# A change to a kernel

A Trainium2 kernel in raw Bass. Each change is traced through the code before it is run; then its result is given, and at the end why.

## The inputs

From the reference program:

~~~python
kernel_name = 'mk_macaron_d1_jaxref_r8_e65a92'
_drawn_inputs = setup_inputs
def setup_inputs(seed: int=0):
    np.random.seed(seed)
    _w = jnp.asarray
    def _L0_attn_setup():
        import jax, jax.numpy as jnp
        import numpy as np
        HEADS = 16
        def _split_heads(t, h):
            b, y, hd = t.shape
            d = hd // h
            return t.reshape(b, y, h, d).transpose(0, 2, 1, 3).reshape(b * h, y, d)
        def _merge_heads(t, b, h):
            bh, y, d = t.shape
            return t.reshape(b, h, y, d).transpose(0, 2, 1, 3).reshape(b, y, h * d)
        key = jax.random.key(seed)
        ks = jax.random.split(key, 5)
        B, S, D = (8, 512, 128)
        scale = 1.0 / np.sqrt(D)
        x = jax.random.normal(ks[0], (B, S, D), dtype=jnp.float32)
        Wq = jax.random.normal(ks[1], (D, D), dtype=jnp.float32) * scale
        Wk = jax.random.normal(ks[2], (D, D), dtype=jnp.float32) * scale
        Wv = jax.random.normal(ks[3], (D, D), dtype=jnp.float32) * scale
        Wo = jax.random.normal(ks[4], (D, D), dtype=jnp.float32) * scale
        return {'x': x, 'Wq': Wq, 'Wk': Wk, 'Wv': Wv, 'Wo': Wo}
    _L0_attn_in = _L0_attn_setup()
    def _L0_ffn_setup():
        import jax, jax.numpy as jnp
        import numpy as np
        B, S, H = (4, 256, 128)
        E, K = (8, 2)
        I_R, I_S = (4 * H, 8 * H)
        CAP_FACTOR = 1.25
        SCALE = 1.0
        key = jax.random.key(seed)
        ks = jax.random.split(key, 9)
        std = 0.02
        return {'x': jax.random.normal(ks[0], (B, S, H), jnp.float32), 'router_w': std * jax.random.normal(ks[1], (E, H), jnp.float32), 'rg': std * jax.random.normal(ks[2], (E, H, I_R), jnp.float32), 'ru': std * jax.random.normal(ks[3], (E, H, I_R), jnp.float32), 'rd': std * jax.random.normal(ks[4], (E, I_R, H), jnp.float32), 'sg': std * jax.random.normal(ks[5], (H, I_S), jnp.float32), 'su': std * jax.random.normal(ks[6], (H, I_S), jnp.float32), 'sd': std * jax.random.normal(ks[7], (I_S, H), jnp.float32)}
    _L0_ffn_in = _L0_ffn_setup()
    _d = {'L0_attn_x': _L0_attn_in['x'], 'L0_attn_Wq': _L0_attn_in['Wq'], 'L0_attn_Wk': _L0_attn_in['Wk'], 'L0_attn_Wv': _L0_attn_in['Wv'], 'L0_attn_Wo': _L0_attn_in['Wo'], 'L0_ffn_router_w': _L0_ffn_in['router_w'], 'L0_ffn_rg': _L0_ffn_in['rg'], 'L0_ffn_ru': _L0_ffn_in['ru'], 'L0_ffn_rd': _L0_ffn_in['rd'], 'L0_ffn_sg': _L0_ffn_in['sg'], 'L0_ffn_su': _L0_ffn_in['su'], 'L0_ffn_sd': _L0_ffn_in['sd']}
    _x0 = _d['L0_attn_x']
    _d['L0_attn_x'] = jax.random.normal(jax.random.fold_in(jax.random.key(seed), 1), (8, 256, 128), dtype=_x0.dtype)
    del _x0
    return _d
def setup_inputs(seed=0):
    import zlib
    import numpy as np
    out = dict(_drawn_inputs(seed))
    spreads = {}
    factors = {'L0_ffn_router_w': 8.0,
     'L0_ffn_rg': 8.0,
     'L0_ffn_ru': 8.0,
     'L0_ffn_rd': 8.0,
     'L0_ffn_sg': 3.635,
     'L0_ffn_su': 3.592,
     'L0_ffn_sd': 3.624}
    for name, (base, spread) in spreads.items():
        noise = np.random.default_rng([zlib.crc32(name.encode()), seed]).standard_normal(out[name].shape)
        drawn = base * np.exp(spread * noise) if base else spread * noise
        out[name] = jnp.asarray(drawn.astype(out[name].dtype))
    for name, factor in factors.items():
        out[name] = (out[name] * factor).astype(out[name].dtype)
    return out
~~~

## The kernel

This version passes the check below. Parts that the changes do not touch are left out, as marked.

~~~python
from contextlib import ExitStack
import concourse.bass as bass
from concourse import mybir
ALU = mybir.AluOpType
ACT = mybir.ActivationFunctionType
AX = mybir.AxisListType
F32 = mybir.dt.float32
F32R = mybir.dt.float32r
BF16 = mybir.dt.bfloat16
U32 = mybir.dt.uint32
P = 128
def macaron_block_kernel(nc, x, w_gate_up, w_down, w_attn, w_router, consts, out):
    T, H = x.shape
    LAYERS = 2
    E = w_router.shape[1]
    HT = w_down.shape[1] // P
    HT_EXPERT = 4 * H // P
    HT_SHARED = HT - E * HT_EXPERT
    CAP = max(int(1.25 * T / E), 1)
    TILES = T // P
    TPC = 4
    CHUNKS = TILES // TPC
    C = TPC * P
    SEQ = 2 * P
    BPC = C // SEQ
    HEAD = 8
    TOP = 2
    BLOCKS = [(j * P, min(P, CAP - j * P)) for j in range((CAP + P - 1) // P)]
    NB = len(BLOCKS)
    ROW = H + 4
    COL_ID, COL_E0, COL_W1, COL_DW = H, H + 1, H + 2, H + 3
    FAR = 4096
    LN_EPS = 1e-5
    RMS_EPS = 1.1920928955078125e-07
    SCALE = float(HEAD) ** -0.5
# ... lines 36 to 42 stand in the diff
    units, slots, first_slot, last_slot = [], [], {}, {}
    for l in range(LAYERS):
        for kind, i in order[l]:
            u = len(units)
            units.append((kind, l, i))
            tiles = HT_SHARED if kind == SHARED else HT_EXPERT
            base = 0 if kind == SHARED else HT_SHARED + i * HT_EXPERT
            first_slot[u] = len(slots)
            for k in range(tiles):
                slots.append((u, k, tiles, base + k, C if kind == SHARED else CAP))
            last_slot[u] = len(slots) - 1
# ... lines 54 to 88 stand in the diff
        def pb(name, shape):
            return ctx.enter_context(nc.psum_tensor(name, shape, F32))
        def sem(name):
            return ctx.enter_context(nc.semaphore(name))
        rows_dram = [nc.dram_tensor(f"rows_{l}", [E * CAP, ROW], F32, kind="Internal").ap() for l in range(LAYERS)]
        sums_dram = [nc.dram_tensor(f"sums_{l}", [T + P, H], F32, kind="Internal").ap() for l in range(LAYERS)]
        cst = sb("cst", [P, 3 * P])
        ident, block_mask = cst[:, 0:P], cst[:, P:2 * P]
# ... lines 97 to 107 stand in the diff
        wgu_hi = sb("wgu_hi", [P, HT * 2 * P], F32R)
        wgu_lo = sb("wgu_lo", [P, HT * 2 * P], F32R)
        wd = sb("wd", [P, HT * P])
        X = sb("X", [P, TILES, H])
        XN = sb("XN", [P, TILES, ROW])
        xT_hi = sb("xT_hi", [P, CHUNKS, C], F32R)
        xT_lo = sb("xT_lo", [P, CHUNKS, C], F32R)
        S = sb("S", [P, 2, C])
        Hd = sb("Hd", [P, H_RING, C])
        oT = sb("oT", [P, C])
        xg = sb("xg", [P, XG_RING, NB, ROW])
        xgT_hi = sb("xgT_hi", [P, 2, CAP], F32R)
        xgT_lo = sb("xgT_lo", [P, 2, CAP], F32R)
        wsl = sb("wsl", [P, XG_RING, NB])
        yw = sb("yw", [P, 2, NB, H])
        sums = sb("sums", [P, 2, TPC, H])
        NLN = (LAYERS + 1) * CHUNKS
# ... lines 125 to 132 stand in the diff
        choice = sb("choice", [P, 2, TOP, TPC, E])
        mask = sb("mask", [P, 2, TPC, E], BF16)
        seen = sb("seen", [P, 2, E], BF16)
        seen_c = sb("seen_c", [P, E])
        gap = sb("gap", [P, 2, TPC])
        tanh_gap = sb("tanh_gap", [P, 2, TPC])
        late = sb("late", [P, TPC, E])
        place = sb("place", [P, TPC, E])
# ... lines 141 to 160 stand in the diff
        psM = [pb(f"psM{i}", [P, C]) for i in range(2)]
        const_in = sem("const_in")
        x_in = [sem(f"x_in{c}") for c in range(CHUNKS)]
        attn_in = sem("attn_in")
        down_in = [sem(f"down_in{i}") for i in range(2)]
        raw_in = [sem(f"raw_in{i}") for i in range(RAW_RING)]
# ... lines 167 to 173 stand in the diff
        kq_read, attn_added = sem("kq_read"), sem("attn_added")
        dve_step, pool_step = sem("dve_step"), sem("pool_step")
        ln_stats, ln_pow, xn_done = sem("ln_stats"), sem("ln_pow"), sem("xn_done")
        an_stats, an_pow, xa_done = sem("an_stats"), sem("an_pow"), sem("xa_done")
        xT_turned, xT_hi_done, xT_lo_done = sem("xT_turned"), sem("xT_hi_done"), sem("xT_lo_done")
        logits_done, masks_done, gap_done, tanh_done = sem("logits_done"), sem("masks_done"), sem("gap_done"), sem("tanh_done")
        ranks_done, places_done = sem("ranks_done"), sem("places_done")
        dispatched = [sem(f"dispatched{l}") for l in range(LAYERS)]
        rows_in = [sem(f"rows_in{i}") for i in range(XG_RING)]
        xg_turned, xg_hi_done, xg_lo_done = sem("xg_turned"), sem("xg_hi_done"), sem("xg_lo_done")
        added = sem("added")
        sums_in = [sem(f"sums_in{i}") for i in range(2)]
        combined = sem("combined")
        xa_turned, xaT_done = sem("xa_turned"), sem("xaT_done")
        gram_ps, gram_sb, gq_ps, gq_sb, kq_ps = sem("gram_ps"), sem("gram_sb"), sem("gq_ps"), sem("gq_sb"), sem("kq_ps")
        zs_done, zt_done, zb_done = sem("zs_done"), sem("zt_done"), sem("zb_done")
        pv_ps, pv_sb, mix_ps, mix_sb, attn_ps = sem("pv_ps"), sem("pv_sb"), sem("mix_ps"), sem("mix_sb"), sem("attn_ps")
        stored = sem("stored")
        x_t = x.rearrange("(t p) h -> p t h", p=P)
        out_t = out.rearrange("(t p) h -> p t h", p=P)
        def tiles_of(c):
            return slice(c * TPC, (c + 1) * TPC)
        def gidx(l, e):
            return l * E + e
        def raw_ready(eng, p):
            eng.wait_ge(raw_in[p % RAW_RING], 16 * (p // RAW_RING + 1))
        block = ctx.enter_context(nc.Block())
        @block.sync
        def _(sp):
            def piece(p):
                if p >= RAW_RING:
# ... lines 205 to 237 stand in the diff
                        sp.wait_ge(added, 16 * NB * (g - XG_RING + 1))
                    full = CAP // P
                    sp.dma_start(xg[:, g % XG_RING, 0:full, :],
                                 rows_dram[l][e * CAP:e * CAP + full * P, :].rearrange("(j p) c -> p j c", p=P))\
                        .then_inc(rows_in[g % XG_RING], 16)
                    for r0, n in BLOCKS[full:]:
                        sp.dma_start(xg[0:n, g % XG_RING, full, :],
                                     rows_dram[l][e * CAP + r0:e * CAP + r0 + n, :]).then_inc(rows_in[g % XG_RING], 16)
                sp.wait_ge(added, 16 * NB * E * (l + 1))
# ... lines 247 to 258 left out
        def _(pe):
            reader = [None, None]
            def take(bank, *read):
                if reader[bank]:
                    pe.wait_ge(*reader[bank])
                reader[bank] = read
                return psM[bank]
# ... lines 266 to 287 left out
            def down(n):
                u, k, tiles, ht, N = slots[n]
                pe.wait_ge(hidden_done, n + 1)
                if k == 0 and u >= 2:
                    pe.wait_ge(out_copied, u - 1)
                if u == 0 and k == 0:
                    pe.wait_ge(down_in[0], 16)
                if units[u][0] == EXPERT and k == 0:
                    pe.wait_ge(down_in[1], 16)
                pe.matmul(psD[u % 2][:, 0:N], wd[:, ht * P:(ht + 1) * P], Hd[:, n % H_RING, 0:N],
                          start=(k == 0), stop=(k == tiles - 1)).then_inc(down_done, 1)
            def transpose(q):
                c = q % CHUNKS
                ps = take(0, xT_lo_done, q + 1)
                pe.wait_ge(xn_done, q + 1)
                for t in range(TPC):
                    mm = pe.transpose(ps[:, t * P:(t + 1) * P], XN[:, c * TPC + t, 0:H], ident)
                mm.then_inc(xT_turned, 1)
# ... lines 306 to 316 stand in the diff
                pe.wait_ge(masks_done, q + 1)
                ps = take(1, ranks_read, q + 1)
                m = mask[:, q % 2]
                mm = pe.matmul(ps[:, 0:TPC * E], tri[:], m.rearrange("p t e -> p (t e)"), start=True, stop=True)
                for d in range(1, TPC):
                    mm = pe.matmul(ps[:, d * E:TPC * E], ones[:], m[:, 0:TPC - d, :].rearrange("p t e -> p (t e)"),
# ... lines 323 to 326 left out
                mm.then_inc(ranks_done, 1)
# ... lines 328 to 334 left out
            def out_turn(u):
# ... lines 336 to 338 left out
                if kind == SHARED:
                    for t in range(TPC):
                        mm = pe.transpose(ps[:, t * P:(t + 1) * P], oT[:, t * P:(t + 1) * P], ident)
                else:
                    for j, (r0, n) in enumerate(BLOCKS):
                        mm = pe.transpose(ps[0:n, j * P:(j + 1) * P], oT[:, r0:r0 + n], ident)
                mm.then_inc(out_turned, 1)
            def a_turn(c):
                ps = take(0, xaT_done, c + 1)
                pe.wait_ge(xa_done, c + 1)
# ... lines 349 to 393 stand in the diff
            pe.wait_ge(const_in, 32)
            pe.wait_ge(bf_ready, 2)
# ... lines 396 to 410 stand in the diff
                if n >= 2:
                    act.wait_ge(hidden_done, n - 1)
                act.activation(S[:, n % 2, 0:N], psG[n % 2][:, 0:N], ACT.Silu).then_inc(silu_done, 1)
            def split(p):
                raw_ready(act, p)
                act.copy(wgu_hi[:, p * PIECE:(p + 1) * PIECE], raw[:, p % RAW_RING, :]).then_inc(hi_split, 1)
            def transpose(q):
                act.wait_ge(xT_turned, q + 1)
                act.copy(xT_hi[:, q % CHUNKS, :], psM[0][:]).then_inc(xT_hi_done, 1)
            def route(q):
                act.wait_ge(gap_done, q + 1)
                act.activation(tanh_gap[:, q % 2, :], gap[:, q % 2, :], ACT.Tanh, scale=0.5).then_inc(tanh_done, 1)
            def gathered(le):
                g = gidx(*le)
                act.wait_ge(xg_turned, g + 1)
                act.copy(xgT_hi[:, g % 2, :], psM[0][:, 0:CAP]).then_inc(xg_hi_done, 1)
            def out_copy(u):
                N = slots[last_slot[u]][4]
                act.wait_ge(down_done, last_slot[u] + 1)
                if u:
                    act.wait_ge(out_turned, u)
                act.copy(oT[:, 0:N], psD[u % 2][:, 0:N]).then_inc(out_copied, 1)
            def a_turn(c):
                act.wait_ge(xa_turned, c + 1)
# ... lines 435 to 465 stand in the diff
            def then(ins):
                steps[0] += 1
                ins.then_inc(dve_step, 1)
                dve.wait_ge(dve_step, steps[0])
            def hidden(n):
                N = slots[n][4]
                dve.wait_ge(silu_done, n + 1)
                if n >= H_RING:
                    dve.wait_ge(down_done, n - H_RING + 1)
                dve.tensor_tensor(Hd[:, n % H_RING, 0:N], S[:, n % 2, 0:N], psU[n % 2][:, 0:N], ALU.mult)\
                    .then_inc(hidden_done, 1)
            def split(p):
                dve.wait_ge(hi_split, p + 1)
                cols = slice(p * PIECE, (p + 1) * PIECE)
                dve.tensor_tensor(wgu_lo[:, cols], raw[:, p % RAW_RING, :], wgu_hi[:, cols].bitcast(F32), ALU.subtract)\
                    .then_inc(lo_split, 1)
            def stats(k, c, done):
                for t in range(TPC):
                    ins = dve.bn_stats(stat[:, k, t, :], X[:, c * TPC + t, :])
                then(ins)
# ... lines 486 to 509 stand in the diff
                dve.tensor_tensor(xT_lo[:, c, :], psM[0][:], xT_hi[:, c, :].bitcast(F32), ALU.subtract)\
                    .then_inc(xT_lo_done, 1)
            def route(q):
# ... lines 513 to 521 stand in the diff
                    ins = dve.max(top_v[:, r, t, :], logit[:, t, :])
                then(ins)
                dve.tensor_tensor(gap[:, r, :], top_v[:, r, :, 0], top_v[:, r, :, 1], ALU.subtract).then_inc(gap_done, 1)
                for t in range(TPC):
                    ins = dve.max_index(top_i[:, r, t, :], top_v[:, r, t, :], logit[:, t, :])
# ... lines 527 to 531 left out
                ins.then_inc(masks_done, 1)
# ... lines 533 to 567 left out
            def out_turn(u):
# ... lines 569 to 575 left out
                else:
# ... lines 577 to 582 left out
                    ins.then_inc(out_read, 1)
            def add_sums(k, c):
                dve.wait_ge(sums_in[k % 2], 16 * (k // 2 + 1))
                ins = dve.tensor_tensor(X[:, tiles_of(c), :], X[:, tiles_of(c), :], sums[:, k % 2], ALU.add)
                ins.then_inc(combined, 1)
                dve.wait_ge(combined, k + 1)
            def combine(c):
                add_sums(c, c)
# ... lines 591 to 624 stand in the diff
            def a_out(c):
                dve.wait_ge(attn_ps, c + 1)
                rows = X[:, tiles_of(c), :].rearrange("p t h -> p (t h)")
                ins = dve.tensor_tensor(rows, psM[0][:], rows, ALU.add)
# ... lines 629 to 649 stand in the diff
            def then(ins):
# ... lines 651 to 676 stand in the diff
                            out=rows_dram[l], out_offset=bass.IndirectOffsetOnAxis(ap=place_u[:, q, k, t:t + 1], axis=0),
                            in_=XN[:, c * TPC + t, :], in_offset=None, bounds_check=E * CAP - 1, oob_is_err=False,
                        ).then_inc(dispatched[l], 16)
# ... lines 680 to 685 stand in the diff
                    pool.indirect_dma_start(
                        out=sums_dram[l],
# ... lines 688 to 713 stand in the diff
def kernel(**inputs):
    import numpy as np
    import concourse.bacc as bacc
# ... lines 717 to 720 left out
    B, S, H = x.shape
    T = B * S
    E = a["L0_ffn_rg"].shape[0]
# ... lines 724 to 730 left out
    down = np.concatenate([hidden_first(a["L0_ffn_sd"]), hidden_first(a["L0_ffn_rd"])], axis=1)
# ... lines 732 to 748 left out
~~~

## The check

Each version is built for the chip and then run in the instruction-level simulator with its race detector on. The run must end, and the outputs must be finite and agree with the reference within bounds. A version can fail by a data race, a semaphore race, a deadlock, NaN or inf, wrong values, a read of memory that it has not written, or a refusal by the build. The simulator fills memory that was never written with NaN and refuses most reads of bytes that still belong to an earlier tile.

## Change 1, to the kernel above

~~~diff
--- before.py
+++ after.py
@@ -36,7 +36,7 @@
     HPP = 2
     PIECES = HT // HPP
     PIECE = HPP * 2 * P
-    RAW_RING, XG_RING, H_RING, XA_RING = 4, 3, 3, 3
+    RAW_RING, XG_RING, H_RING, XA_RING = 4, 6, 3, 3
     SHARED, EXPERT = "shared", "expert"
     order = [[(SHARED, 0), (SHARED, 1)] + [(EXPERT, e) for e in range(E)] + [(SHARED, 2), (SHARED, 3)],
              [(SHARED, 0), (SHARED, 1), (SHARED, 2)] + [(EXPERT, e) for e in range(E)] + [(SHARED, 3)]]
@@ -54,35 +54,38 @@
     unit_of = {v: u for u, v in enumerate(units)}
     NSLOT = len(slots)
     stages = {}
-    def at(slot, name, arg):
-        stages.setdefault(slot, []).append((name, arg))
-    for name in ("ln", "apply", "transpose"):
-        at(-1, name, 0)
-    for p in (0, 1):
-        at(-1, "split", p)
-    at(1, "split", 2)
-    at(3, "split", 3)
-    for slot, name, q in ((0, "route", 0), (0, "ln", 1), (0, "ln", 2), (1, "ln", 3), (1, "rank", 0),
-                          (1, "apply", 1), (1, "transpose", 1), (2, "route", 1), (2, "apply", 2),
-                          (3, "transpose", 2), (3, "rank", 1), (4, "route", 2), (4, "apply", 3),
-                          (5, "transpose", 3), (5, "rank", 2), (6, "route", 3), (7, "rank", 3)):
-        at(slot, name, q)
+    def at(half_slot, name, arg):
+        stages.setdefault(half_slot, []).append((name, arg))
+    for name, arg in (("ln", 0), ("ln", 1), ("apply", 0), ("ln", 2), ("transpose", 0), ("split", 0), ("split", 1)):
+        at(-1, name, arg)
+    for slot, half, name, arg in (
+            (0, 1, "route", 0), (0, 1, "apply", 1), (1, 0, "split", 2), (1, 1, "rank", 0), (1, 1, "transpose", 1),
+            (2, 1, "ln", 3), (2, 1, "apply", 2), (3, 0, "split", 3), (3, 1, "route", 1), (3, 1, "transpose", 2),
+            (4, 1, "rank", 1), (5, 1, "route", 2), (5, 1, "apply", 3), (6, 1, "rank", 2), (6, 1, "transpose", 3),
+            (8, 1, "route", 3), (9, 1, "rank", 3)):
+        at(2 * slot + half, name, arg)
     for p in range(4, PIECES):
-        at(p, "split", p)
+        at(2 * (p + 6) if p < 10 else 2 * (p + 5), "split", p)
     for u, (kind, l, i) in enumerate(units):
-        at(last_slot[u] + 2, "out_copy", u)
-        at(last_slot[u] + 3, "out_turn", u)
+        at(2 * (last_slot[u] + 2) + 1, "out_copy", u)
+        at(2 * (last_slot[u] + 3), "out_turn", u)
         if kind == EXPERT:
-            at(first_slot[u] - (1 if i == 0 else 2), "gathered", (l, i))
-    for c, s in enumerate((53, 54, 59, 67)):
-        for d, name in ((0, "combine"), (1, "a_apply"), (1, "a_turn"), (2, "a_gram"), (3, "a_gq"), (4, "a_kq"),
-                        (5, "a_soft"), (6, "a_pv"), (7, "a_mix"), (8, "a_out")):
-            at(s + d, name, c)
-        for d, name in ((8, "ln"), (9, "apply"), (9, "transpose"), (11, "route"), (12, "rank")):
-            at(s + d, name, CHUNKS + c)
+            at(2 * (first_slot[u] - (1 if i == 0 else 2)) + 1, "gathered", (l, i))
+    groups = ((0, 1), (2,), (3,))
+    for g, s in enumerate((108, 126, 134)):
+        for d, name in ((5, "a_gram"), (6, "a_gq"), (7, "a_kq"), (9, "a_soft"), (10, "a_pv"), (11, "a_mix")):
+            at(s + d + len(groups[g]) - 1, name, g)
+        for j, c in enumerate(groups[g]):
+            for d, name in ((0, "combine"), (3, "a_apply"), (4, "a_turn")):
+                at(s + d + j, name, c)
+            s2 = s + j + len(groups[g]) - 1
+            at(s2 + 12, "a_out", c)
+            for d, name in ((12, "ln"), (15, "apply"), (16, "transpose"), (20 + 2 * j, "route"), (22 + 2 * j, "rank")):
+                at(s2 + d, name, CHUNKS + c)
     for c, s in enumerate((125, 126, 127, 130)):
-        at(s, "finish", c)
-    LAST = max(stages)
+        at(2 * s + 1, "finish", c)
+    LAST = max(stages) // 2
+    group_of = {c: g for g, cs in enumerate(groups) for c in cs}
     with ExitStack() as ctx:
         def sb(name, shape, dt=F32):
             return ctx.enter_context(nc.sbuf_tensor(name, shape, dt))
@@ -97,11 +100,14 @@
         wa = sb("wa", [P, 4 * P])
         wqT, wkT, wv, woT = (wa[:, i * P:(i + 1) * P] for i in range(4))
         wr = sb("wr", [P, E])
+        wr_hi = sb("wr_hi", [P, E], F32R)
+        wr_lo = sb("wr_lo", [P, E], F32R)
         tri = sb("tri", [P, P], BF16)
         ones = sb("ones", [P, P], BF16)
         iota_e = sb("iota_e", [P, E])
         slot_base = sb("slot_base", [P, E])
-        mhalf = sb("mhalf", [P, 2, TPC])
+        mhalf = sb("mhalf", [P, TPC])
+        warm = sb("warm", [P, TPC])
         init_row = sb("init_row", [P, ROW])
         zeros = sb("zeros", [P, C])
         raw = sb("raw", [P, RAW_RING, PIECE])
@@ -125,8 +131,11 @@
         stat = sb("stat", [P, NLN, TPC, 6])
         mv = sb("mv", [P, NLN, TPC, 2])
         var_eps = sb("var_eps", [P, NLN, TPC])
-        pow_in = sb("pow_in", [P, NLN, 2, TPC])
-        pow_out = sb("pow_out", [P, NLN, 2, TPC])
+        rstd = sb("rstd", [P, NLN, TPC])
+        neg_mean = sb("neg_mean", [P, NLN, TPC])
+        shift = sb("shift", [P, NLN, TPC])
+        msq = sb("msq", [P, NLN, TPC])
+        rrms = sb("rrms", [P, LAYERS * CHUNKS, TPC])
         logit = sb("logit", [P, TPC, E])
         top_v = sb("top_v", [P, 2, TPC, 8])
         top_i = sb("top_i", [P, 2, TPC, 8], U32)
@@ -141,20 +150,21 @@
         picked = sb("picked", [P, TOP, TPC, E])
         place_f = sb("place_f", [P, TOP, TPC])
         place_u = sb("place_u", [P, LAYERS * CHUNKS, TOP, TPC], U32)
+        NBG = max(len(g) for g in groups) * BPC
         xaT = sb("xaT", [P, XA_RING, C])
-        gram = sb("gram", [P, 2, BPC, P])
-        gq = sb("gq", [P, 2, BPC, P])
-        kq = sb("kq", [P, BPC, P])
-        zc = sb("zc", [P, BPC, HEAD])
-        zmax = sb("zmax", [P, BPC])
-        zs = sb("zs", [P, 2, BPC, HEAD])
-        zt = sb("zt", [P, 2, BPC, HEAD])
-        znum = sb("znum", [P, BPC, HEAD])
-        zden = sb("zden", [P, BPC, HEAD])
-        zsum = sb("zsum", [P, BPC])
-        zb = sb("zb", [P, 2, BPC, P])
-        pv = sb("pv", [P, 2, BPC, P])
-        mix = sb("mix", [P, 2, BPC, P])
+        gram = sb("gram", [P, NBG, P])
+        gq = sb("gq", [P, NBG, P])
+        kq = sb("kq", [P, NBG, P])
+        zc = sb("zc", [P, NBG, HEAD])
+        zmax = sb("zmax", [P, NBG])
+        zs = sb("zs", [P, NBG, HEAD])
+        zt = sb("zt", [P, NBG, HEAD])
+        znum = sb("znum", [P, NBG, HEAD])
+        zden = sb("zden", [P, NBG, HEAD])
+        zsum = sb("zsum", [P, NBG])
+        zb = sb("zb", [P, NBG, P])
+        pv = sb("pv", [P, NBG, P])
+        mix = sb("mix", [P, NBG, P])
         psG = [pb(f"psG{i}", [P, C]) for i in range(2)]
         psU = [pb(f"psU{i}", [P, C]) for i in range(2)]
         psD = [pb(f"psD{i}", [P, C]) for i in range(2)]
@@ -167,7 +177,10 @@
         hi_split, lo_split = sem("hi_split"), sem("lo_split")
         bf_ready = sem("bf_ready")
         pool_const, dve_const = sem("pool_const"), sem("dve_const")
-        init_done = sem("init_done")
+        rows_init = [sem(f"rows_init{l}") for l in range(LAYERS)]
+        sums_init = [sem(f"sums_init{l}") for l in range(LAYERS)]
+        wr_hi_done, wr_done = sem("wr_hi_done"), sem("wr_done")
+        rms_pow = sem("rms_pow")
         gu_done, silu_done, hidden_done, down_done = sem("gu_done"), sem("silu_done"), sem("hidden_done"), sem("down_done")
         out_copied, out_turned = sem("out_copied"), sem("out_turned")
         out_read, logits_read, ranks_read = sem("out_read"), sem("logits_read"), sem("ranks_read")
@@ -205,33 +218,44 @@
                     sp.wait_ge(lo_split, p - RAW_RING + 1)
                 sp.dma_start(raw[:, p % RAW_RING, :], w_gate_up[:, p * PIECE:(p + 1) * PIECE])\
                     .then_inc(raw_in[p % RAW_RING], 16)
-            sp.dma_start(X[:, tiles_of(0), :], x_t[:, tiles_of(0), :]).then_inc(x_in[0], 16)
-            piece(0)
-            sp.dma_start(X[:, tiles_of(1), :], x_t[:, tiles_of(1), :]).then_inc(x_in[1], 16)
-            sp.dma_start(X[:, tiles_of(2), :], x_t[:, tiles_of(2), :]).then_inc(x_in[2], 16)
-            piece(1)
-            sp.dma_start(wd[:, 0:HT_SHARED * P], w_down[:, 0:HT_SHARED * P]).then_inc(down_in[0], 16)
-            sp.dma_start(X[:, tiles_of(3), :], x_t[:, tiles_of(3), :]).then_inc(x_in[3], 16)
-            piece(2)
-            sp.wait_ge(pool_const, 2)
-            sp.wait_ge(dve_const, 1)
-            for l in range(LAYERS):
+            def load_x(c):
+                sp.dma_start(X[:, tiles_of(c), :], x_t[:, tiles_of(c), :]).then_inc(x_in[c], 16)
+            def init_rows(l):
                 sp.dma_start(rows_dram[l].rearrange("(i p) c -> p i c", p=P),
-                             init_row[:].unsqueeze(1).to_broadcast([P, E * CAP // P, ROW])).then_inc(init_done, 16)
-            piece(3)
-            for l in range(LAYERS):
+                             init_row[:].unsqueeze(1).to_broadcast([P, E * CAP // P, ROW])).then_inc(rows_init[l], 16)
+            def init_sums(l):
                 for c in range(CHUNKS):
                     sp.dma_start(sums_dram[l][c * C:(c + 1) * C, :].rearrange("(p t) h -> p (t h)", p=P), zeros[:])\
-                        .then_inc(init_done, 16)
-                sp.dma_start(sums_dram[l][T:T + P, :], zeros[:, 0:H]).then_inc(init_done, 16)
+                        .then_inc(sums_init[l], 16)
+                sp.dma_start(sums_dram[l][T:T + P, :], zeros[:, 0:H]).then_inc(sums_init[l], 16)
+            load_x(0)
+            piece(0)
+            load_x(1)
+            piece(1)
+            load_x(2)
+            sp.dma_start(wd[:, 0:HT_SHARED * P], w_down[:, 0:HT_SHARED * P]).then_inc(down_in[0], 16)
+            load_x(3)
+            piece(2)
+            piece(3)
+            sp.wait_ge(pool_const, 2)
+            init_rows(0)
+            for p in range(4, 8):
+                piece(p)
+            sp.dma_start(wd[:, HT_SHARED * P:], w_down[:, HT_SHARED * P:]).then_inc(down_in[1], 16)
+            sp.wait_ge(dve_const, 1)
+            init_sums(0)
+            for p in range(8, 12):
+                piece(p)
             sp.dma_start(wa[:], w_attn).then_inc(attn_in, 16)
-            piece(4)
-            sp.dma_start(wd[:, HT_SHARED * P:], w_down[:, HT_SHARED * P:]).then_inc(down_in[1], 16)
-            for p in range(5, PIECES):
+            for p in range(12, PIECES - 4):
                 piece(p)
+            init_rows(1)
+            init_sums(1)
             for l in range(LAYERS):
                 for e in range(E):
                     g = gidx(l, e)
+                    if l == 0 and 2 * e >= 2 and PIECES - 5 + e < PIECES:
+                        piece(PIECES - 5 + e)
                     if e == 0:
                         sp.wait_ge(dispatched[l], 16 * TOP * TILES)
                     if g >= XG_RING:
@@ -306,11 +330,13 @@
             def route(q):
                 c = q % CHUNKS
                 pe.wait_ge(xT_lo_done, q + 1)
+                if q == 0:
+                    pe.wait_ge(wr_done, 1)
                 ps = take(1, logits_read, q + 1)
                 for t in range(TPC):
-                    for part, buf in enumerate((xT_hi, xT_lo)):
-                        mm = pe.matmul(ps[:, t * E:(t + 1) * E], buf[:, c, t * P:(t + 1) * P].bitcast(F32), wr[:],
-                                       start=(part == 0), stop=(part == 1))
+                    o = slice(t * P, (t + 1) * P)
+                    for j, (xs, ws) in enumerate(((xT_hi, wr_hi), (xT_hi, wr_lo), (xT_lo, wr_hi))):
+                        mm = pe.matmul(ps[:, t * E:(t + 1) * E], xs[:, c, o], ws[:], start=(j == 0), stop=(j == 2))
                 mm.then_inc(logits_done, 1)
             def rank(q):
                 c = q % CHUNKS
@@ -349,45 +375,47 @@
                 for t in range(TPC):
                     mm = pe.transpose(ps[:, t * P:(t + 1) * P], XN[:, c * TPC + t, 0:H], ident)
                 mm.then_inc(xa_turned, 1)
-            def a_gram(c):
-                ps = take(1, gram_sb, c + 1)
+            def a_gram(g):
+                ps = take(1, gram_sb, g + 1)
                 tpb = TPC // BPC
-                for b in range(BPC):
+                for b in range(len(groups[g]) * BPC):
                     for t in range(tpb):
-                        rows = XN[:, c * TPC + b * tpb + t, 0:H]
+                        rows = XN[:, groups[g][0] * TPC + b * tpb + t, 0:H]
                         mm = pe.matmul(ps[:, b * P:(b + 1) * P], rows, rows, start=(t == 0), stop=(t == tpb - 1))
                 mm.then_inc(gram_ps, 1)
-            def a_gq(c):
-                ps = take(0, gq_sb, c + 1)
-                pe.wait_ge(gram_sb, c + 1)
-                if c == 0:
+            def a_gq(g):
+                ps = take(0, gq_sb, g + 1)
+                pe.wait_ge(gram_sb, g + 1)
+                if g == 0:
                     pe.wait_ge(attn_in, 16)
-                for b in range(BPC):
-                    mm = pe.matmul(ps[:, b * P:(b + 1) * P], gram[:, c % 2, b, :], wqT, start=True, stop=True)
+                for b in range(len(groups[g]) * BPC):
+                    mm = pe.matmul(ps[:, b * P:(b + 1) * P], gram[:, b, :], wqT, start=True, stop=True)
                 mm.then_inc(gq_ps, 1)
-            def a_kq(c):
-                ps = take(1, kq_read, c + 1)
-                pe.wait_ge(gq_sb, c + 1)
-                pe.matmul(ps[:, 0:BPC * P], wkT, gq[:, c % 2].rearrange("p b q -> p (b q)"), start=True, stop=True)\
+            def a_kq(g):
+                ps = take(1, kq_read, g + 1)
+                pe.wait_ge(gq_sb, g + 1)
+                nb = len(groups[g]) * BPC
+                pe.matmul(ps[:, 0:nb * P], wkT, gq[:, 0:nb].rearrange("p b q -> p (b q)"), start=True, stop=True)\
                     .then_inc(kq_ps, 1)
-            def a_pv(c):
-                ps = take(0, pv_sb, c + 1)
-                pe.wait_ge(zb_done, c + 1)
-                for b in range(BPC):
-                    mm = pe.matmul(ps[:, b * P:(b + 1) * P], zb[:, c % 2, b, :], wv, start=True, stop=True)
+            def a_pv(g):
+                ps = take(0, pv_sb, g + 1)
+                pe.wait_ge(zb_done, g + 1)
+                for b in range(len(groups[g]) * BPC):
+                    mm = pe.matmul(ps[:, b * P:(b + 1) * P], zb[:, b, :], wv, start=True, stop=True)
                 mm.then_inc(pv_ps, 1)
-            def a_mix(c):
-                ps = take(1, mix_sb, c + 1)
-                pe.wait_ge(pv_sb, c + 1)
-                for b in range(BPC):
-                    mm = pe.matmul(ps[:, b * P:(b + 1) * P], pv[:, c % 2, b, :], woT, start=True, stop=True)
+            def a_mix(g):
+                ps = take(1, mix_sb, g + 1)
+                pe.wait_ge(pv_sb, g + 1)
+                for b in range(len(groups[g]) * BPC):
+                    mm = pe.matmul(ps[:, b * P:(b + 1) * P], pv[:, b, :], woT, start=True, stop=True)
                 mm.then_inc(mix_ps, 1)
             def a_out(c):
                 ps = take(0, attn_added, c + 1)
-                pe.wait_ge(mix_sb, c + 1)
+                pe.wait_ge(mix_sb, group_of[c] + 1)
+                b0 = (c - groups[group_of[c]][0]) * BPC
                 for t in range(TPC):
                     mm = pe.matmul(ps[:, t * P:(t + 1) * P], xaT[:, c % XA_RING, t * P:(t + 1) * P],
-                                   mix[:, c % 2, t * BPC // TPC, :], start=True, stop=True)
+                                   mix[:, b0 + t * BPC // TPC, :], start=True, stop=True)
                 mm.then_inc(attn_ps, 1)
             do = dict(transpose=transpose, route=route, rank=rank, gathered=gathered, out_turn=out_turn,
                       a_turn=a_turn, a_gram=a_gram, a_gq=a_gq, a_kq=a_kq, a_pv=a_pv, a_mix=a_mix, a_out=a_out)
@@ -396,15 +424,37 @@
             for n in range(-1, LAST + 1):
                 if 0 <= n < NSLOT:
                     gate_up(n)
-                if 2 <= n < NSLOT + 2:
-                    down(n - 2)
-                for name, arg in stages.get(n, ()):
-                    if name in do:
-                        do[name](arg)
+                for half in range(2):
+                    if half == 1 and 2 <= n < NSLOT + 2:
+                        down(n - 2)
+                    for name, arg in stages.get(2 * n + half, ()):
+                        if name in do:
+                            do[name](arg)
         @block.scalar
         def _(act):
             act.dma_start(cst[:], consts).then_inc(const_in, 16)
             act.dma_start(wr[:], w_router).then_inc(const_in, 16)
+            act.wait_ge(pool_const, 1)
+            act.activation(warm[:], mhalf[:], ACT.Silu)
+            act.wait_ge(const_in, 32)
+            act.copy(wr_hi[:], wr[:]).then_inc(wr_hi_done, 1)
+            def normalise(k, c, done):
+                for t in range(TPC):
+                    ins = act.activation(XN[:, c * TPC + t, 0:H], X[:, c * TPC + t, :], ACT.Identity,
+                                         bias=shift[:, k, t:t + 1], scale=rstd[:, k, t:t + 1])
+                ins.then_inc(done, 1)
+            def apply(q):
+                if q == 0:
+                    return
+                act.wait_ge(ln_pow, q + 1)
+                if q >= CHUNKS:
+                    act.wait_ge(gram_ps, group_of[q - CHUNKS] + 1)
+                normalise(q, q % CHUNKS, xn_done)
+            def a_apply(c):
+                act.wait_ge(an_pow, c + 1)
+                if c == 0:
+                    act.wait_ge(dispatched[0], 16 * TOP * TILES)
+                normalise(LAYERS * CHUNKS + c, c, xa_done)
             def silu(n):
                 N = slots[n][4]
                 act.wait_ge(gu_done, n + 1)
@@ -435,31 +485,37 @@
                 if c >= XA_RING:
                     act.wait_ge(attn_ps, c - XA_RING + 1)
                 act.copy(xaT[:, c % XA_RING, :], psM[0][:]).then_inc(xaT_done, 1)
-            def small(c, ps_done, bank, dst, done, used):
-                act.wait_ge(ps_done, c + 1)
-                if c >= 2:
-                    act.wait_ge(used, c - 1)
-                act.copy(dst[:, c % 2].rearrange("p b q -> p (b q)"), psM[bank][:, 0:BPC * P])\
-                    .then_inc(done, 1)
-            def a_gram(c):
-                small(c, gram_ps, 1, gram, gram_sb, gq_ps)
-            def a_gq(c):
-                small(c, gq_ps, 0, gq, gq_sb, kq_ps)
-            def a_soft(c):
-                act.wait_ge(zs_done, c + 1)
-                act.activation(zt[:, c % 2], zs[:, c % 2], ACT.Tanh, scale=0.5 * SCALE).then_inc(zt_done, 1)
-            def a_pv(c):
-                small(c, pv_ps, 0, pv, pv_sb, mix_ps)
-            def a_mix(c):
-                small(c, mix_ps, 1, mix, mix_sb, attn_ps)
-            do = dict(split=split, transpose=transpose, route=route, gathered=gathered, out_copy=out_copy, a_turn=a_turn,
+            def small(g, ps_done, bank, dst, done, used):
+                act.wait_ge(ps_done, g + 1)
+                if g >= 1:
+                    act.wait_ge(used, g)
+                nb = len(groups[g]) * BPC
+                act.copy(dst[:, 0:nb].rearrange("p b q -> p (b q)"), psM[bank][:, 0:nb * P]).then_inc(done, 1)
+            def a_gram(g):
+                small(g, gram_ps, 1, gram, gram_sb, gq_ps)
+            def a_gq(g):
+                small(g, gq_ps, 0, gq, gq_sb, kq_ps)
+            def a_soft(g):
+                act.wait_ge(zs_done, g + 1)
+                nb = len(groups[g]) * BPC
+                act.activation(zt[:, 0:nb], zs[:, 0:nb], ACT.Tanh, scale=0.5 * SCALE).then_inc(zt_done, 1)
+            def a_pv(g):
+                small(g, pv_ps, 0, pv, pv_sb, mix_ps)
+            def a_mix(g):
+                act.wait_ge(mix_ps, g + 1)
+                if g >= 1:
+                    act.wait_ge(attn_ps, groups[g][0])
+                small(g, mix_ps, 1, mix, mix_sb, mix_ps)
+            do = dict(split=split, apply=apply, a_apply=a_apply, transpose=transpose, route=route, gathered=gathered, out_copy=out_copy,
+                      a_turn=a_turn,
                       a_gram=a_gram, a_gq=a_gq, a_soft=a_soft, a_pv=a_pv, a_mix=a_mix)
             for n in range(-1, LAST + 1):
-                if 0 <= n < NSLOT:
-                    silu(n)
-                for name, arg in stages.get(n, ()):
-                    if name in do:
-                        do[name](arg)
+                for half in range(2):
+                    if half == 1 and 0 <= n < NSLOT:
+                        silu(n)
+                    for name, arg in stages.get(2 * n + half, ()):
+                        if name in do:
+                            do[name](arg)
         @block.vector
         def _(dve):
             steps = [0]
@@ -486,24 +542,20 @@
                 for t in range(TPC):
                     ins = dve.bn_aggr(mv[:, k, t, :], stat[:, k, t, :])
                 then(ins)
-                then(dve.tensor_scalar(pow_in[:, k, 0, :], mv[:, k, :, 1], LN_EPS, None, ALU.add))
-                then(dve.reciprocal(var_eps[:, k, :], pow_in[:, k, 0, :]))
-                then(dve.tensor_tensor(var_eps[:, k, :], var_eps[:, k, :], mv[:, k, :, 1], ALU.mult))
-                dve.tensor_scalar(pow_in[:, k, 1, :], var_eps[:, k, :], RMS_EPS, None, ALU.add).then_inc(done, 1)
-            def normalise(k, c, done):
-                for t in range(TPC):
-                    ins = dve.tensor_scalar(XN[:, c * TPC + t, 0:H], X[:, c * TPC + t, :], mv[:, k, t, 0:1],
-                                            pow_out[:, k, 0, t:t + 1], ALU.subtract, ALU.mult)
-                ins.then_inc(done, 1)
+                dve.tensor_scalar(neg_mean[:, k, :], mv[:, k, :, 0], -1.0, None, ALU.mult)
+                dve.tensor_scalar(var_eps[:, k, :], mv[:, k, :, 1], LN_EPS, None, ALU.add).then_inc(done, 1)
             def ln(q):
                 if q < CHUNKS:
                     dve.wait_ge(x_in[q], 16)
                 stats(q, q % CHUNKS, ln_stats)
             def apply(q):
+                if q:
+                    return
                 dve.wait_ge(ln_pow, q + 1)
-                if q >= CHUNKS:
-                    dve.wait_ge(gram_ps, q - CHUNKS + 1)
-                normalise(q, q % CHUNKS, xn_done)
+                for t in range(TPC):
+                    ins = dve.tensor_scalar(XN[:, t, 0:H], X[:, t, :], mv[:, q, t, 0:1], rstd[:, q, t:t + 1],
+                                            ALU.subtract, ALU.mult)
+                ins.then_inc(xn_done, 1)
             def transpose(q):
                 dve.wait_ge(xT_hi_done, q + 1)
                 c = q % CHUNKS
@@ -513,9 +565,10 @@
                 r = q % 2
                 if q >= 2:
                     dve.wait_ge(ranks_done, q - 1)
+                dve.wait_ge(rms_pow, q + 1)
                 dve.wait_ge(logits_done, q + 1)
                 ins = dve.tensor_tensor(logit[:], psM[1][:, 0:TPC * E].rearrange("p (t e) -> p t e", e=E),
-                                        pow_out[:, q, 1, :].unsqueeze(2).to_broadcast([P, TPC, E]), ALU.mult)
+                                        rrms[:, q, :].unsqueeze(2).to_broadcast([P, TPC, E]), ALU.mult)
                 ins.then_inc(logits_read, 1)
                 dve.wait_ge(logits_read, q + 1)
                 for t in range(TPC):
@@ -591,34 +644,32 @@
                 stats(LAYERS * CHUNKS + c, c, an_stats)
             def finish(c):
                 add_sums(CHUNKS + c, c)
-            def a_apply(c):
-                dve.wait_ge(an_pow, c + 1)
-                if c == 0:
-                    dve.wait_ge(dispatched[0], 16 * TOP * TILES)
-                normalise(LAYERS * CHUNKS + c, c, xa_done)
-            def a_kq(c):
-                dve.wait_ge(kq_ps, c + 1)
-                ins = dve.tensor_tensor(kq[:], psM[1][:, 0:BPC * P].rearrange("p (b q) -> p b q", b=BPC),
-                                        block_mask.unsqueeze(1).to_broadcast([P, BPC, P]), ALU.mult)
+            def a_kq(g):
+                nb = len(groups[g]) * BPC
+                dve.wait_ge(kq_ps, g + 1)
+                ins = dve.tensor_tensor(kq[:, 0:nb], psM[1][:, 0:nb * P].rearrange("p (b q) -> p b q", b=nb),
+                                        block_mask.unsqueeze(1).to_broadcast([P, nb, P]), ALU.mult)
                 ins.then_inc(kq_read, 1)
-                dve.wait_ge(kq_read, c + 1)
-                then(dve.tensor_reduce(zc[:], kq[:].rearrange("p b (g j) -> p b j g", j=HEAD), AX.X, ALU.add))
-                then(dve.tensor_reduce(zmax[:], zc[:], AX.X, ALU.max))
-                dve.tensor_tensor(zs[:, c % 2], zc[:], zmax[:].unsqueeze(2).to_broadcast([P, BPC, HEAD]), ALU.subtract)\
-                    .then_inc(zs_done, 1)
-            def a_soft(c):
-                dve.wait_ge(zt_done, c + 1)
-                dve.tensor_scalar(znum[:], zt[:, c % 2], 1.0, None, ALU.add)
-                then(dve.tensor_scalar(zden[:], zt[:, c % 2], -1.0, 1.0, ALU.mult, ALU.add))
-                then(dve.reciprocal(zden[:], zden[:]))
-                then(dve.tensor_tensor(znum[:], znum[:], zden[:], ALU.mult))
-                then(dve.tensor_reduce(zsum[:], znum[:], AX.X, ALU.add))
-                then(dve.reciprocal(zsum[:], zsum[:]))
-                then(dve.tensor_tensor(znum[:], znum[:], zsum[:].unsqueeze(2).to_broadcast([P, BPC, HEAD]), ALU.mult))
-                if c >= 2:
-                    dve.wait_ge(pv_ps, c - 1)
-                for b in range(BPC):
-                    ins = dve.tensor_tensor(zb[:, c % 2, b, :].rearrange("p (g j) -> p g j", j=HEAD),
+                dve.wait_ge(kq_read, g + 1)
+                then(dve.tensor_reduce(zc[:, 0:nb], kq[:, 0:nb].rearrange("p b (g j) -> p b j g", j=HEAD), AX.X, ALU.add))
+                then(dve.tensor_reduce(zmax[:, 0:nb], zc[:, 0:nb], AX.X, ALU.max))
+                dve.tensor_tensor(zs[:, 0:nb], zc[:, 0:nb], zmax[:, 0:nb].unsqueeze(2).to_broadcast([P, nb, HEAD]),
+                                  ALU.subtract).then_inc(zs_done, 1)
+            def a_soft(g):
+                nb = len(groups[g]) * BPC
+                num, den, total = znum[:, 0:nb], zden[:, 0:nb], zsum[:, 0:nb]
+                dve.wait_ge(zt_done, g + 1)
+                dve.tensor_scalar(num, zt[:, 0:nb], 1.0, None, ALU.add)
+                then(dve.tensor_scalar(den, zt[:, 0:nb], -1.0, 1.0, ALU.mult, ALU.add))
+                then(dve.reciprocal(den, den))
+                then(dve.tensor_tensor(num, num, den, ALU.mult))
+                then(dve.tensor_reduce(total, num, AX.X, ALU.add))
+                then(dve.reciprocal(total, total))
+                then(dve.tensor_tensor(num, num, total.unsqueeze(2).to_broadcast([P, nb, HEAD]), ALU.mult))
+                if g >= 1:
+                    dve.wait_ge(pv_ps, g)
+                for b in range(nb):
+                    ins = dve.tensor_tensor(zb[:, b, :].rearrange("p (g j) -> p g j", j=HEAD),
                                             block_mask.rearrange("p (g j) -> p g j", j=HEAD),
                                             znum[:, b, :].unsqueeze(1).to_broadcast([P, P // HEAD, HEAD]), ALU.mult)
                 ins.then_inc(zb_done, 1)
@@ -629,21 +680,25 @@
                 ins.then_inc(attn_added, 1)
                 dve.wait_ge(attn_added, c + 1)
             do = dict(split=split, ln=ln, apply=apply, transpose=transpose, route=route, rank=rank, gathered=gathered,
-                      out_turn=out_turn, combine=combine, finish=finish, a_apply=a_apply, a_kq=a_kq, a_soft=a_soft,
+                      out_turn=out_turn, combine=combine, finish=finish, a_kq=a_kq, a_soft=a_soft,
                       a_out=a_out)
-            dve.memset(zeros[:], 0.0)
-            dve.memset(xg[:], 0.0).then_inc(dve_const, 1)
-            dve.wait_ge(dve_const, 1)
-            dve.wait_ge(const_in, 32)
-            dve.tensor_copy(tri[:], cst[:, 2 * P:3 * P]).then_inc(bf_ready, 1)
-            dve.memset(ones[:], 1.0).then_inc(bf_ready, 1)
-            dve.wait_ge(pool_const, 2)
+            def start():
+                dve.wait_ge(const_in, 32)
+                dve.tensor_copy(tri[:], cst[:, 2 * P:3 * P]).then_inc(bf_ready, 1)
+                dve.memset(ones[:], 1.0).then_inc(bf_ready, 1)
+                dve.wait_ge(wr_hi_done, 1)
+                dve.tensor_tensor(wr_lo[:], wr[:], wr_hi[:].bitcast(F32), ALU.subtract).then_inc(wr_done, 1)
+                dve.memset(zeros[:], 0.0).then_inc(dve_const, 1)
+                dve.wait_ge(pool_const, 3)
             for n in range(-1, LAST + 1):
-                if 0 <= n < NSLOT:
-                    hidden(n)
-                for name, arg in stages.get(n, ()):
-                    if name in do:
-                        do[name](arg)
+                for half in range(2):
+                    if half == 1 and 0 <= n < NSLOT:
+                        hidden(n)
+                    for name, arg in stages.get(2 * n + half, ()):
+                        if name in do:
+                            do[name](arg)
+                        if (name, arg) == ("ln", 1):
+                            start()
         @block.gpsimd
         def _(pool):
             steps = [0]
@@ -651,26 +706,36 @@
                 steps[0] += 1
                 ins.then_inc(pool_step, 1)
                 pool.wait_ge(pool_step, steps[0])
-            then(pool.memset(mhalf[:], -0.5))
+            pool.memset(mhalf[:], -0.5).then_inc(pool_const, 1)
             then(pool.memset(init_row[:], 0.0))
             pool.iota(init_row[:, COL_ID:COL_ID + 1].bitcast(U32), pattern=[[0, 1]], base=T, channel_multiplier=1)\
                 .then_inc(pool_const, 1)
             then(pool.iota(XN[:, :, COL_ID].bitcast(U32), pattern=[[P, TILES]], base=0, channel_multiplier=1))
             then(pool.iota(iota_e[:], pattern=[[1, E]], base=0, channel_multiplier=0, allow_small_or_imprecise_dtypes=True))
             then(pool.iota(slot_base[:], pattern=[[CAP, E]], base=0, channel_multiplier=0, allow_small_or_imprecise_dtypes=True))
-            pool.memset(wsl[:], 0.0).then_inc(pool_const, 1)
-            def powers(k, ready, need, done):
-                pool.wait_ge(ready, need)
-                pool.tensor_tensor(pow_out[:, k], pow_in[:, k], mhalf[:], ALU.pow).then_inc(done, 1)
+            then(pool.memset(wsl[:], 0.0))
+            pool.memset(xg[:], 0.0).then_inc(pool_const, 1)
+            pool.wait_ge(pool_const, 3)
+            def rsqrt_var(k, done):
+                ins = pool.tensor_tensor(rstd[:, k], var_eps[:, k], mhalf[:], ALU.pow)
+                then(ins)
+                pool.tensor_tensor(shift[:, k], neg_mean[:, k], rstd[:, k], ALU.mult).then_inc(done, 1)
             def ffn_pow(q):
-                powers(q, ln_stats, q + 1, ln_pow)
+                pool.wait_ge(ln_stats, q + 1)
+                rsqrt_var(q, ln_pow)
+            def ffn_rms(q):
+                then(pool.tensor_tensor(msq[:, q], rstd[:, q], rstd[:, q], ALU.mult))
+                then(pool.tensor_tensor(msq[:, q], msq[:, q], mv[:, q, :, 1], ALU.mult))
+                then(pool.tensor_scalar(msq[:, q], msq[:, q], RMS_EPS, None, ALU.add))
+                pool.tensor_tensor(rrms[:, q], msq[:, q], mhalf[:], ALU.pow).then_inc(rms_pow, 1)
             def attn_pow(c):
-                powers(LAYERS * CHUNKS + c, an_stats, c + 1, an_pow)
+                pool.wait_ge(an_stats, c + 1)
+                rsqrt_var(LAYERS * CHUNKS + c, an_pow)
             def dispatch(q, tiles=range(TPC)):
                 l, c = q // CHUNKS, q % CHUNKS
                 pool.wait_ge(places_done, q + 1)
-                if q == 0:
-                    pool.wait_ge(init_done, 16 * LAYERS * (CHUNKS + 2))
+                if c == 0:
+                    pool.wait_ge(rows_init[l], 16)
                 for t in tiles:
                     for k in range(TOP):
                         pool.indirect_dma_start(
@@ -680,6 +745,8 @@
             def add_outputs(l, e):
                 g = gidx(l, e)
                 pool.wait_ge(out_read, unit_of[(EXPERT, l, e)] + 1)
+                if e == 0:
+                    pool.wait_ge(sums_init[l], 16 * (CHUNKS + 1))
                 if g:
                     pool.wait_ge(added, 16 * NB * g)
                 for j, (r0, n) in enumerate(BLOCKS):
@@ -688,26 +755,38 @@
                         out_offset=bass.IndirectOffsetOnAxis(ap=xg[0:n, g % XG_RING, j, COL_ID:COL_ID + 1].bitcast(U32), axis=0),
                         in_=yw[0:n, g % 2, j, :], in_offset=None, compute_op=ALU.add,
                     ).then_inc(added, 16)
-            half = range(TPC // 2), range(TPC // 2, TPC)
-            for q in range(CHUNKS):
-                ffn_pow(q)
-            for q in range(CHUNKS):
-                dispatch(q)
+            ffn_pow(0)
+            ffn_pow(1)
+            ffn_rms(0)
+            ffn_pow(2)
+            ffn_rms(1)
+            ffn_pow(3)
+            dispatch(0)
+            ffn_rms(2)
+            dispatch(1)
+            ffn_rms(3)
+            dispatch(2)
+            dispatch(3)
             for e in range(E):
                 add_outputs(0, e)
             attn_pow(0)
             attn_pow(1)
-            attn_pow(2)
             ffn_pow(4)
             ffn_pow(5)
-            dispatch(4, half[0])
+            ffn_rms(4)
+            attn_pow(2)
+            ffn_rms(5)
+            dispatch(4, range(0, 1))
             attn_pow(3)
+            dispatch(4, range(1, 3))
             ffn_pow(6)
-            dispatch(4, half[1])
-            dispatch(5)
-            dispatch(6, half[0])
+            ffn_rms(6)
+            dispatch(4, range(3, 4))
+            dispatch(5, range(0, 3))
             ffn_pow(7)
-            dispatch(6, half[1])
+            ffn_rms(7)
+            dispatch(5, range(3, 4))
+            dispatch(6)
             dispatch(7)
             for e in range(E):
                 add_outputs(1, e)
~~~

### Trace

1. The diff, in order.
- `XG_RING` 3→6: `xg`, `wsl`, `rows_in`.
- The stage table moves to half slots, with new places for many stages and attention groups (0,1), (2), (3).
- New SBUF: `wr_hi`, `wr_lo`, `warm`, `rstd`, `neg_mean`, `shift`, `msq`, `rrms`; `mhalf` shrinks; the attention buffers become single buffers of `NBG` blocks.
- New semaphores: `rows_init`, `sums_init`, `wr_hi_done`, `wr_done`, `rms_pow`.
- SP: load order; four raw pieces move inside the gather loop.
- PE: F32R router with three products; attention by group; half-slot loop.
- ACT: `normalise`, `apply` for q≥1, `a_apply`, `warm`, `wr_hi`, `small`.
- DVE: `stats` tail, `apply(0)`, `start()`, grouped softmax.
- Pool: constants, the `xg` memset, `rsqrt_var`, `ffn_rms`, a new order.

2. Sizes: T=2048, E=8, CAP=320, NB=3, ROW=132, HT=40, HT_SHARED=8, PIECES=20, BPC=2, NBG=4, NLN=12. Bytes per partition:
- constants, `raw`, `zeros`: 15056
- `wgu_hi` and `wgu_lo`: 81920
- `wd`: 20480
- `X`, `XN`: 16640
- `xT` pair: 16384
- `S`, `Hd`, `oT`: 12288
- `xg`: 6·3·132·4 = 9504
- `xgT` pair, `wsl`, `yw`, `sums`: 12360
- `stat` to `place_u`: 4832
- `xaT`: 6144
- attention: six of 2048 plus 672, so 12960

The total is 208568. The Trainium skill's SBUF page gives 224 KiB less 16 KiB of scratch, about 208 KiB. That leaves about 4,200 bytes, so it fits. A group uses at most 4·128 fp32 columns, exactly one PSUM bank.

3. Can the stage order hang? Unit slots: layer 0 shared 0–15, experts 16–47, shared 48–63; layer 1 shared 64–87, experts 88–119, shared 120–127.
- First trips: `ln 0, ln 1, start, apply 0, ln 2, transpose 0, split 0, split 1` at -1. `start()` waits for `wr_hi_done`, which ACT raises in its preamble, and for `pool_const` 3, which Pool raises with no wait on DVE. PE's initial `bf_ready` 2 comes from there.
- Splits: piece p≥4 is first used at slot 2p+8. Split 4 is at slot 10 (use 16), split 10 at 15 (use 28), split 19 at 24 (use 46). Split 2 at slot 1 precedes slot 4; split 3 at slot 3 precedes slot 6.
- Middle: layer 1 `transpose(4)` is at half 109+16=125, before gate_up 64 at 128; `transpose(5)` at 126, before 144; 6 at 142, before 160; 7 at 150, before 240. `rank(7)` at 156 precedes `gathered(1,0)` at 175.
- Last: shared 3's `out_turn` is at 260 and `finish(3)` at 261, so `LAST` is 130 and both are visited.
All engines walk one stage list, so no cycle comes from it.

4. Can Pool's order hang? `route(0)` needs `rms_pow` 1, behind `ffn_pow(1)`, whose `ln 1` is at -1. `apply(3)` needs `ln_pow` 4, before `dispatch(0)`. `ffn_rms(2)` stands behind `dispatch(0)`, needing rank 0 (slot 1), before route 2 (slot 5). `ffn_rms(3)` needs rank 1 (slot 4), before route 3 (slot 8). In layer 1, `ffn_rms(5)` follows `attn_pow(2)`: combine 2 at 126, route 5 at 132. `attn_pow(3)` follows a part of `dispatch(4)`: rank 4 at 131, a_apply 3 at 137. `ffn_pow(6)` needs ln 6 at 138, for apply 6 at 141. `ffn_pow(7)` needs ln 7 at 146, for apply 7 at 149. Each need precedes its consumer.

5. Does SP block itself? `piece(15)` waits for split 11 (slot 16). Pieces 16–19 are issued at e=1..4 and wait for splits 12–15 (slots 17–20); splits 16–19 are at slots 21–24. Rows for e=1 follow split 12 (slot 17), needed by `gathered(0,1)` at slot 18 half 1. The first ring wait is g=6, after piece 19. It closes. A row slot is reused after `added` 16·3·(g-5), which covers expert g-6.

6. `xn_done` now has two producers: DVE for q=0, ACT after. Could ACT's increment meet PE's wait for 1? ACT runs `transpose(0)` at -1, waiting for `xT_turned` 1, which PE raises only past that wait. `apply(1)` comes later at half 1. Closed by `act.wait_ge(xT_turned, q + 1)`.

7. The `xg` memset moved to Pool, and SP waits only for `pool_const` 2. Could a row DMA race with it? Pool executes `pool.wait_ge(pool_const, 3)` before any dispatch, and SP waits for `dispatched[0]` 512. Closed. `pool_const` rises in program order: `mhalf`, `iota` behind a `then`, then `xg`. ACT reads `mhalf` after 1, SP reads `init_row` after 2.

8. XN and X on ACT. `a_apply(0)` overwrites XN after `dispatched[0]`. DVE lost that wait; its layer 1 writes of XN columns in `rank(4)` follow ACT through `xn_done`, PE, `xT` and the logits. `apply(4)` waits for `gram_ps` 1; group 0's turns at 112 and 113 precede its gram at 114 on PE, whose matmuls complete in order by the skill's TensorE page. X is rewritten by `a_out` after `attn_ps`, which follows `xa_done`. Combine 3 at 134 follows shared 3's out_turn at 132.

9. New values. `rstd` is followed by `then`; `shift` raises `ln_pow`, so ACT sees both. `neg_mean` has no increment, but `var_eps` after it on DVE's FIFO carries `done`. X·rstd − mean·rstd is the old normalisation. `rrms` = (rstd²·var+eps)^-0.5 equals the old one; `msq` steps each wait, and `route` waits for `rms_pow`.

10. Single-buffered attention: `gram` waits for `gq_ps` g, `gq` for `kq_ps` g, `pv` for `mix_ps` g, `zb` for `pv_ps` g. `mix` waits for `attn_ps` 2 at g=1 and 3 at g=2, the a_outs of earlier groups. `zs` is rewritten after DVE waited for `zt_done`; `zt` after `zs_done` g+1, behind the earlier DVE reads. `a_out` uses b0 = 0, 2, 0, 0, right for its chunk.

11. The router drops the lo·lo product, a term far below the hi parts; a flipped top-2 choice needs a near tie. `wr_lo` is written before PE's `wr_done` wait. DRAM: dispatch waits for `rows_init[l]` 16, adds for `sums_init[l]` 16·5, which match one and five DMAs. The omitted `out_turn` and `sums` lines are unchanged.

12. The forecast is a pass. The riskiest new access is ACT's overwriting of XN in `a_apply` and `apply`, closed by the `dispatched[0]` and `gram_ps` waits; the tight SBUF total leaves about 4,200 bytes. No step left a fault open.

Verdict before the run: it passes the check (chance of passing: 83 in 100).

### Result

The version deadlocked.

~~~text
DeadlockException: Deadlock detected!
simulate(): machine quiescent with 17 timeline(s) still parked — deadlock:
  Core 0: PE waits for SP, SP waits for DVE, DVE waits for ACT, ACT waits for PE.
  Core 0: PE is stuck at I-445 (Matmult, kernel.py:359): rows_in0 (Sem154) is 0 and must be >= 32. SP I-102 (DMACopy, kernel.py:264) would add 16, but comes 7 instructions after I-94, where SP is stuck; 5 more instructions wou
~~~

## Trying a fix

PE stands in `gathered` for `rows_in0` 32: two 16-count DMAs, likely expert 0's. SP must add them after I-94; seven instructions separate I-94 from I-102. The message is cut after "5 more instructions wou". `for p in range(12, PIECES - 4)` issues pieces 12 to 15 before any gather. `piece(15)` waits for `lo_split` 12, which is split 11. `at(2 * (p + 6) if p < 10 else 2 * (p + 5), "split", p)` puts it at half slot 32, but `gathered(0, 0)` is at 31. ACT waits there for PE's `xg_turned`, so DVE never gets `hi_split` 12. Step 5 checked split 11 only against its slot. The repair must issue rows for expert 0 before piece 15. Moving the load in SP keeps the stage table; the other ring pieces follow one expert later, with no second inversion.

~~~diff
--- before.py
+++ after.py
@@ -248,5 +248,5 @@
                 piece(p)
             sp.dma_start(wa[:], w_attn).then_inc(attn_in, 16)
-            for p in range(12, PIECES - 4):
+            for p in range(12, PIECES - 5):
                 piece(p)
             init_rows(1)
@@ -255,6 +255,6 @@
                 for e in range(E):
                     g = gidx(l, e)
-                    if l == 0 and 2 * e >= 2 and PIECES - 5 + e < PIECES:
-                        piece(PIECES - 5 + e)
+                    if l == 0 and 1 <= e <= 5:
+                        piece(PIECES - 6 + e)
                     if e == 0:
                         sp.wait_ge(dispatched[l], 16 * TOP * TILES)
~~~

Before expert 0's rows SP now waits at most for split 10, at half slot 30, ahead of the gather at 31. Pieces 15 to 19 precede the rows of experts 1 to 5 and wait for splits 11 to 15 at slots 16 to 20; their own splits stand at 20 to 24. Expert 1 gathers at slot 18. Each piece is still issued once, before the first `XG_RING` wait at g=6. A race or numeric fault hidden behind the deadlock is the remaining risk. Chance of passing: 82 in 100.

The patched version passed the check.

The run confirms that the deadlock is gone (not run on a chip). The patch cures it and keeps the new stage table and ring sizes. Piece 15 gives up its place ahead of `init_rows(1)`, and pieces 16 to 19 each follow one more expert's rows. "The repair must issue rows for expert 0 before piece 15" is too strict: a place for split 11 ahead of half slot 31 in the stage table would also meet piece 15's wait before the gather (not run).

## Why change 1 failed

The deciding rule comes from the code: SP issues in program order, so a piece's wait must be met by a split that DVE reaches before it needs the rows queued behind that piece. Before the change, `at(p, "split", p)` put split 15, the last that any piece waits for, ahead of the first `gathered` in slot 15's list.

The waits are the kernel's own semaphores, so a chip would hang too (not run).

The trace in hindsight. Step 5 failed. It wrote "`piece(15)` waits for split 11 (slot 16)" and then tested only expert 1's rows, before "It closes." It passed over expert 0, although the printed `(1 if i == 0 else 2)` gives that expert's gather a place of its own, nearer to its first slot than the others have.

Step 3's "All engines walk one stage list, so no cycle comes from it" is also false as a ground: SP has its own order and walks no stage list. Step 12's forecast fell with these two.

The change delayed the splits and left the first gather's slot where it was. The patched version leaves both there and moves the loads on SP instead.

To carry over. When a change delays the stages that free a load ring, take the last ring load queued ahead of each gather on the DMA-issuing engine and compare the half slot of the split that it waits for with the half slot of that gather's consumer, starting with the first gather.
